# Staged loading of the second expert bias, and a shorter tile-table computation on the tensor engine

A Trainium2 kernel in raw Bass, reviewed for correctness before it was run.

## The reference

~~~python
import numpy as np
import jax
import jax.numpy as jnp
def _softmax(x, axis=-1):
    return jax.nn.softmax(x, axis=axis)
def _gelu(x):
    return jax.nn.gelu(x, approximate=True)
def _silu(x):
    return jax.nn.silu(x)
def _sigmoid(x):
    return jax.nn.sigmoid(x)
def _layernorm(x, axis=-1, eps=1e-05):
    m = jnp.mean(x, axis=axis, keepdims=True)
    v = jnp.var(x, axis=axis, keepdims=True)
    return (x - m) / jnp.sqrt(v + eps)
def _scatter_add(tgt, idx, src, axis=0):
    return tgt.at[idx].add(src)
def _segment_sum(src, seg, n):
    return jax.ops.segment_sum(src, seg, n)
kernel_name = 'mk_adj_ffn_d1_adj_r2_760814'
def setup_inputs(seed: int=0):
    np.random.seed(seed)
    _w = jnp.asarray
    def _rec_inputs():
        import jax
        import jax.numpy as jnp
        _gk = jax.random.key(seed)
        x = -0.0002928 + 1 * jax.random.normal(jax.random.fold_in(_gk, 1), (32, 256, 128), jnp.float32)
        _a = jax.random.bernoulli(jax.random.fold_in(_gk, 2), 0.0078125, (256, 256))
        adj = _a.astype(jnp.int32)
        return (x, adj)
    x, adj = _rec_inputs()
    def _L0_gnn_setup():
        import jax, jax.numpy as jnp
        import numpy as np
        NEG_BIG = -9000000000000000.0
        key = jax.random.key(seed)
        k1, k2, k3, k4 = jax.random.split(key, 4)
        bs, N, Fin, Fout = (8, 1024, 128, 128)
        x = jax.random.normal(k1, (bs, N, Fin), dtype=jnp.float32)
        adj = jax.random.randint(k2, (N, N), 0, 2, dtype=jnp.int32)
        W = jax.random.normal(k3, (Fin, Fout), dtype=jnp.float32) * (1.414 / np.sqrt(Fin))
        a = jax.random.normal(k4, (2 * Fout, 1), dtype=jnp.float32) * 0.1
        return {'x': x, 'adj': adj, 'W': W, 'a': a}
    _L0_gnn_all = _L0_gnn_setup()
    _L0_gnn_in = {k: v for k, v in _L0_gnn_all.items() if k in ('W', 'a')}
    del _L0_gnn_all
    def _L0_ffn_setup():
        import jax, jax.numpy as jnp
        import numpy as np
        D_IN, D_HID, D_OUT = (128, 256, 128)
        N_EXPERTS, TOP_K = (64, 2)
        B, S = (8, 2048)
        key = jax.random.key(seed)
        ks = jax.random.split(key, 8)
        scale_in = 1.0 / np.sqrt(D_IN)
        scale_hid = 1.0 / np.sqrt(D_HID)
        return {'x': jax.random.normal(ks[0], (B, S, D_IN), dtype=jnp.float32), 'Wr': jax.random.uniform(ks[1], (D_IN, N_EXPERTS), jnp.float32, -scale_in, scale_in), 'br': jax.random.uniform(ks[2], (N_EXPERTS,), jnp.float32, -scale_in, scale_in), 'W1': jax.random.uniform(ks[3], (N_EXPERTS, D_IN, D_HID), jnp.float32, -scale_in, scale_in), 'b1': jax.random.uniform(ks[4], (N_EXPERTS, D_HID), jnp.float32, -scale_in, scale_in), 'W2': jax.random.uniform(ks[5], (N_EXPERTS, D_HID, D_OUT), jnp.float32, -scale_hid, scale_hid), 'b2': jax.random.uniform(ks[6], (N_EXPERTS, D_OUT), jnp.float32, -scale_hid, scale_hid)}
    _L0_ffn_all = _L0_ffn_setup()
    _L0_ffn_in = {k: v for k, v in _L0_ffn_all.items() if k in ('Wr', 'br', 'W1', 'b1', 'W2', 'b2')}
    del _L0_ffn_all
    return {'x': x, 'adj': adj, 'L0_gnn_W': _L0_gnn_in['W'], 'L0_gnn_a': _L0_gnn_in['a'], 'L0_ffn_Wr': _L0_ffn_in['Wr'], 'L0_ffn_br': _L0_ffn_in['br'], 'L0_ffn_W1': _L0_ffn_in['W1'], 'L0_ffn_b1': _L0_ffn_in['b1'], 'L0_ffn_W2': _L0_ffn_in['W2'], 'L0_ffn_b2': _L0_ffn_in['b2']}
def reference(x, adj, L0_gnn_W, L0_gnn_a, L0_ffn_Wr, L0_ffn_br, L0_ffn_W1, L0_ffn_b1, L0_ffn_W2, L0_ffn_b2):
    import jax
    import jax.numpy as jnp
    def _L0_gnn_ref(x, adj, W, a):
        import jax, jax.numpy as jnp
        import numpy as np
        NEG_BIG = -9000000000000000.0
        alpha = 0.2
        h = jnp.matmul(x, W)
        Fout = h.shape[-1]
        a1, a2 = (a[:Fout, 0], a[Fout:, 0])
        s1 = jnp.einsum('bnf,f->bn', h, a1)
        s2 = jnp.einsum('bnf,f->bn', h, a2)
        e = jax.nn.leaky_relu(s1[:, :, None] + s2[:, None, :], negative_slope=alpha)
        attention = jnp.where(adj[None, :, :] > 0, e, NEG_BIG)
        attention = jax.nn.softmax(attention, axis=-1)
        h_prime = jnp.matmul(attention, h)
        return jax.nn.elu(h_prime)
    def _L0_ffn_ref(x, Wr, br, W1, b1, W2, b2):
        import jax, jax.numpy as jnp
        import numpy as np
        D_IN, D_HID, D_OUT = (128, 256, 128)
        N_EXPERTS, TOP_K = (64, 2)
        B, S = (8, 2048)
        Bx, Sx, D = x.shape
        xf = x.reshape(-1, D)
        T = xf.shape[0]
        E = Wr.shape[1]
        logits = xf @ Wr + br
        topk_logits, topk_idx = jax.lax.top_k(logits, TOP_K)
        gates = jax.nn.softmax(topk_logits, axis=1)
        combine = jnp.zeros((T, E), xf.dtype).at[jnp.arange(T)[:, None], topk_idx].add(gates)
        out = jnp.zeros((T, W2.shape[-1]), xf.dtype)
        for e in range(E):
            h = jax.nn.relu(xf @ W1[e] + b1[e])
            y = h @ W2[e] + b2[e]
            out = out + combine[:, e:e + 1] * y
        return out.reshape(Bx, Sx, -1)
    x = x + _L0_gnn_ref(_layernorm(x, axis=-1), adj, L0_gnn_W, L0_gnn_a)
    x = x + _L0_ffn_ref(_layernorm(x, axis=-1), L0_ffn_Wr, L0_ffn_br, L0_ffn_W1, L0_ffn_b1, L0_ffn_W2, L0_ffn_b2)
    return x
_drawn_inputs = setup_inputs
def setup_inputs(seed=0):
    import zlib
    import numpy as np
    out = dict(_drawn_inputs(seed))
    spreads = {}
    factors = {'L0_ffn_b1': 4.989, 'L0_ffn_b2': 2.886}
    for name, (base, spread) in spreads.items():
        noise = np.random.default_rng([zlib.crc32(name.encode()), seed]).standard_normal(out[name].shape)
        drawn = base * np.exp(spread * noise) if base else spread * noise
        out[name] = jnp.asarray(drawn.astype(out[name].dtype))
    for name, factor in factors.items():
        out[name] = (out[name] * factor).astype(out[name].dtype)
    return out
~~~

## The kernel before

This version passed the check below.

Parts that the change does not touch are left out, as marked.

~~~python
from contextlib import ExitStack
import concourse.bass as bass
import concourse.mybir as mybir
import numpy as np
F32, BF16, I32, U32 = mybir.dt.float32, mybir.dt.bfloat16, mybir.dt.int32, mybir.dt.uint32
ALU, ACT = mybir.AluOpType, mybir.ActivationFunctionType
P = 128
NG, NN, D = 32, 256, 128
T = NG * NN
NT = T // P
GT = NN // P
NE, HID, TOPK = 64, 256, 2
HC = HID // P
ROW = 132
HALF = T // 2
PAD_A, PAD_B = P, 2 * P
REG_A, REG_B = HALF + PAD_A, HALF + PAD_B
MID = NG // 2
TILES = TOPK * NT + NE
WB = HID + HC
EPS = 1e-5
ALPHA = 0.2
NEG_BIG = -9000000000000000.0
LAG_PROJECT, LAG_ATTEND, LAG_RESIDUAL, LAG_ROUTE = 1, 2, 3, 4
STEPS = NG + LAG_ROUTE
STEP_MID = MID + LAG_ROUTE
NR = 4
LOOPS = (range(LAG_ROUTE + NR, STEP_MID), range(STEP_MID + 1, STEP_MID + 9))
PLAN_TILES, PLAN_ROWS = 14, 27
W_PARTS = 8
X_FIRST = (0, 2, 5)
UN = 8
TURNS = TILES // UN
AHEAD = 3
NB = 4
CHUNKS = 8
def build(nc, x, adj, W, a, Wr, br, W1, b1, W2, b2, out):
    xs_a = nc.dram_tensor("early_rows", [NE * REG_A, ROW], F32, kind="Internal").ap()
    xs_b = nc.dram_tensor("late_rows", [NE * REG_B, ROW], F32, kind="Internal").ap()
    ys = nc.dram_tensor("expert_results", [TOPK * T, D], F32, kind="Internal").ap()
    x_v = x.rearrange("g (i p) d -> p (g i) d", p=P)
    out_v = out.rearrange("g (i p) d -> p (g i) d", p=P)
    ys_v = ys.rearrange("(k t p) d -> p k t d", k=TOPK, p=P)
    pads_a = xs_a.rearrange("(e r) w -> r e w", r=REG_A)[0:P, :, :]
    pads_b = xs_b.rearrange("(e r) w -> r e w", r=REG_B)[0:P, :, :]
    ctx = ExitStack()
    with ctx:
        def sb(name, shape, dt=F32):
            return ctx.enter_context(nc.sbuf_tensor(name, shape, dt))
        def ps(name, shape, dt=F32):
            return ctx.enter_context(nc.psum_tensor(name, shape, dt))
        def sem(name):
            return ctx.enter_context(nc.semaphore(name))
        x_all = sb("x_all", [P, NT, D])
        w1b = sb("w1b", [P, NE, WB])
        w2 = sb("w2", [P, NE, HC, D])
        b2b = sb("b2b", [P, NE * D])
        used = [0]
        def early(*shape, dt=F32, parts=P):
            n = int(np.prod(shape)) * mybir.dt.size(dt) // 4
            v = b2b[0:parts, used[0]:used[0] + n]
            used[0] += n
            if dt != F32:
                v = v.bitcast(dt)
            if len(shape) == 2:
                v = v.rearrange("p (a b) -> p a b", a=shape[0])
            return v
        xn = [early(GT, D) for _ in range(2)]
        xnT = [early(NN) for _ in range(2)]
        h = [early(GT, D + 1) for _ in range(2)]
        score = [early(GT, NN) for _ in range(2)]
        pT = [early(GT, NN) for _ in range(2)]
        elu = [early(GT, D) for _ in range(2)]
        xn2T = [early(NN) for _ in range(2)]
        pad = early(ROW)
        mask = early(GT, NN, dt=BF16)
        w_sb = early(D + 1)
        wT = early(D)
        a_sb = sb("a_sb", [P, 2])
        wa2 = sb("wa2", [P, 1])
        wa2b = early(P)
        wr_sb = early(NE)
        br_sb = early(NE, parts=1)
        b1_sb = early(HID, parts=NE)
        col = early(P)
        part = sb("part", [P, 1])
        ident = sb("ident", [P, P])
        identb = sb("identb", [P, P], BF16)
        before = sb("before", [P, P], BF16)
        upto = early(P, dt=BF16)
        onesb = early(P, dt=BF16)
        ones1 = early(P, parts=1)
        starts_a = early(2 * NE, parts=1)
        starts_b = early(2 * NE, parts=1)
        half = early(2, GT)
        b2_late = NE * D - (NR - 2) * GT * TOPK * ROW
        rows = [sb(f"rows{i}", [P, GT, TOPK, ROW]) for i in range(2)]
        rows += [b2b[:, b2_late + i * GT * TOPK * ROW:b2_late + (i + 1) * GT * TOPK * ROW]
                 .rearrange("p (i k w) -> p i k w", i=GT, k=TOPK) for i in range(NR - 2)]
        adj_sb = rows[0][:, 0:GT, :, 0:D].bitcast(I32)
# ... lines 101 to 120 left out
        left_f = early(NE, parts=1)
        left_i = early(NE, dt=I32, parts=1)
        left_src = early(NE, dt=I32, parts=1)
        end_col = sb("end_col", [NE, 2])
        start_col = sb("start_col", [NE, 2])
        n_f = sb("n_f", [NE, 2])
        n_i = sb("n_i", [NE, 2], I32)
        full_i = sb("full_i", [NE, 1], I32)
        rest_i = sb("rest_i", [NE, 1], I32)
        full = sb("full", [NE, 1])
        rest = sb("rest", [NE, 1])
        late_f = sb("late_f", [NE, 1])
        late_i = sb("late_i", [NE, 1], I32)
        late = sb("late", [NE, 1])
        ntb = sb("ntb", [NE, 1], BF16)
        tin = sb("tin", [NE, 1])
        tmid = sb("tmid", [NE, 1])
        tex = sb("tex", [NE, 1])
        row_a = sb("row_a", [NE, 1])
        row_b = sb("row_b", [NE, 1])
        tnum = sb("tnum", [NE, TILES])
        wide = sb("wide", [P, 2 * (P + WB + HC * P)])
        ge, gm, oh_a, oh_b, rv_a, rv_b = (wide[0:NE, i * TILES:(i + 1) * TILES] for i in range(6))
        ends = wide[:, 6 * TILES:6 * TILES + 2 * NE].rearrange("p (i e) -> p i e", i=2)
        onecol = sb("onecol", [P, 1])
        tile_e = sb("tile_e", [1, TILES], I32)
        tile_r = sb("tile_r", [1, TILES], I32)
        xin = [rows[0][:, i // TOPK, i % TOPK, :] for i in range(NB)]
        yout = [rows[1][:, i // TOPK, i % TOPK, 0:D] for i in range(NB)]
        ydest = [dest[i // NB][:, i % NB:i % NB + 1] for i in range(UN)]
        xT = [wide[:, i * P:(i + 1) * P] for i in range(2)]
        wbuf = [wide[:, 2 * P + i * HID:2 * P + (i + 1) * HID] for i in range(2)]
        bias = [negmax[0], negmax[1], den[0], den[1]]
        hT = [wide[:, 2 * (P + HID) + i * HC * P:2 * (P + HID) + (i + 1) * HC * P]
              .rearrange("p (c n) -> p c n", c=HC) for i in range(2)]
        assert used[0] <= b2_late
        bank = [ps(f"bank{i}", [P, 512]) for i in range(8)]
        ps_xT = bank[0][:, 0:NN]
        ps_h = bank[1][:, 0:GT * (D + 1)].rearrange("p (i d) -> p i d", i=GT)
        ps_z = bank[2][:, :].rearrange("p (i n) -> p i n", i=GT)
        ps_pT = bank[3][:, :].rearrange("p (i n) -> p i n", i=GT)
        ps_o = bank[4][:, 0:GT * D].rearrange("p (i d) -> p i d", i=GT)
        ps_rank = bank[5][:, 0:GT * NE].rearrange("p (i e) -> p i e", i=GT)
        ps_lg = bank[6][:, 0:GT * NE].rearrange("p (i e) -> p i e", i=GT)
        ps_x2T = bank[7][:, 0:NN]
        f_xT = [bank[0][:, 0:P], bank[1][:, 0:P]]
        f_h = [bank[2 + i][:, 0:HC * P].rearrange("p (c n) -> p c n", c=HC) for i in range(2)]
        f_y = [bank[4 + i][:, 0:D] for i in range(NB)]
        x_in = [sem(f"x_in{i}") for i in range(len(X_FIRST))]
        small_in, adj_in, w1_in, w2_in, b2_in = (sem(s) for s in ("small_in", "adj_in", "w1_in", "w2_in", "b2_in"))
        pads_out = sem("pads_out")
        iota_done, consts, pad_done, mask_pre, mask_done = (
# ... lines 173 to 202 left out
        def counts_of(engine, u, by=1):
# ... lines 204 to 208 left out
            return count
        def wait_tile(engine, sems, counts, k, apart=False):
            count = counts(k // NB)
            if apart:
# ... lines 213 to 220 left out
        def turns(engine, body):
            body(0, True, False)
            with engine.Fori(1, TURNS - 1, 1) as u:
                body(u, False, False)
            body(TURNS - 1, False, True)
        def word_of(engine, word, most):
            return nc.values_load(word, engines=(engine,), min_val=0, max_val=most,
# ... lines 228 to 260 left out
        def _(sp):
# ... lines 262 to 264 left out
            sp.dma_start(w_sb[:, 0:D], W).then_inc(small_in, 16)
            sp.dma_start(b1_sb, b1).then_inc(small_in, 16)
            sp.dma_start(x_all[:, 4:12, :], x_v[:, 4:12, :]).then_inc(x_in[1], 16)
            sp.dma_start(x_all[:, 12:NT, :], x_v[:, 12:NT, :]).then_inc(x_in[2], 16)
            sp.wait_ge(pad_done, 2)
            for pads in (pads_a, pads_b):
                sp.dma_start(pads, pad[:, None, :].to_broadcast([P, NE, ROW])).then_inc(pads_out, 16)
            for q in range(W_PARTS):
                e = slice(q * NE // W_PARTS, (q + 1) * NE // W_PARTS)
                sp.wait_ge(o_done, 2 * q + 1)
                sp.dma_start(w1b[:, e, 0:HID], W1[e].rearrange("e d n -> d e n")).then_inc(w1_in, 16)
                sp.wait_ge(o_done, 2 * q + 2)
                for c in range(HC):
                    sp.dma_start(w2[:, e, c, :], W2[e, c * P:(c + 1) * P, :].rearrange("e n d -> n e d"))\
                      .then_inc(w2_in, 16)
            sp.wait_ge(left_done, 1)
            sp.wait_ge(pads_out, 32)
            for i in range(NR):
                sp.wait_ge(scattered[i], GT * TOPK * 16 * MID // NR)
            with sp.Fori(0, NE, 1) as e:
                r = word_of(mybir.EngineType.SP, left_src[0:1, bass.ds(e, 1)], NE * REG_A - P)
                sp.dma_start(xs_b[bass.ds(e * REG_B + PAD_B - P, P), :], xs_a[bass.ds(r, P), :])\
                  .then_inc(copied, 16)
            sp.wait_ge(o_done, NG)
            sp.wait_ge(lg_done, NG)
            sp.wait_ge(x1_done, NG)
            sp.wait_ge(counted, 2)
            sp.wait_ge(dest_done, NG)
            b2_flat = b2.rearrange("e d -> (e d)")
            sp.dma_start(b2b[:, 0:b2_late], b2_flat[0:b2_late].partition_broadcast(P)).then_inc(b2_in, 16)
            for i in range(NR):
                sp.wait_ge(scattered[i], GT * TOPK * 16 * NG // NR)
            sp.dma_start(b2b[:, b2_late:], b2_flat[b2_late:].partition_broadcast(P)).then_inc(b2_in, 16)
            sp.wait_ge(table, 2)
            sp.wait_ge(copied, 16 * NE)
            def load(u, first, last):
                row = words_of(mybir.EngineType.SP, tile_r[0:1, bass.ds(u * UN, UN)], NE * (REG_A + REG_B) - P)
                counts = counts_of(sp, u)
                for k in range(UN):
                    r = row[k]
                    if not first or k >= NB:
                        wait_tile(sp, ydest_done, counts, k - NB, apart=True)
                    with sp.If(r < NE * REG_A):
                        sp.dma_start(xin[k % NB], xs_a[bass.ds(within(r, 0, NE * REG_A - P), P), :])\
                          .then_inc(xin_in[k % NB], 16)
                    with sp.Else():
                        sp.dma_start(xin[k % NB], xs_b[bass.ds(within(r - NE * REG_A, 0, NE * REG_B - P), P), :])\
                          .then_inc(xin_in[k % NB], 16)
            turns(sp, load)
            for k in range(NB):
                sp.wait_ge(y_out[k], 16 * TILES // NB)
            sp.wait_ge(fed[NB - 1], TILES // NB)
            res = w1b[:, :, :].rearrange("p e w -> p (e w)")[:, 0:TOPK * NT * D]\
                .rearrange("p (k t d) -> p k t d", k=TOPK, t=NT)
            for c in range(CHUNKS):
                t = slice(c * NT // CHUNKS, (c + 1) * NT // CHUNKS)
# ... lines 321 to 328 left out
        def _(pool):
            exact = dict(allow_small_or_imprecise_dtypes=True)
            pool.iota(col, pattern=[[1, P]], base=0, channel_multiplier=0, **exact).then_inc(iota_done, 1)
            pool.iota(part[:, :], pattern=[[0, 1]], base=0, channel_multiplier=1, **exact).then_inc(iota_done, 1)
            pool.iota(starts_a, pattern=[[0, 2], [REG_A, NE]], base=PAD_A, channel_multiplier=0,
                      **exact).then_inc(iota_done, 1)
# ... lines 335 to 338 left out
            pool.memset(half, -0.5).then_inc(iota_done, 1)
            pool.iota(tnum[:, :], pattern=[[1, TILES]], base=0, channel_multiplier=0, **exact)\
                .then_inc(iota_done, 1)
            pool.wait_ge(mask_pre, 1)
# ... lines 343 to 347 left out
            def body(n, p, late_half, done):
                if n_live := kinds(n):
                    wait_apart(pool, mom_done, done[0])
                    pool.tensor_scalar(veps[p % 2][:, n_live, :], mom[p % 2][:, n_live, :, 1], EPS, 1.0,
                                       ALU.add, ALU.mult).then_inc(veps_done, 1)
                    pool.wait_ge(veps_done, done[0])
                    pool.tensor_tensor(rstd[p % 2][:, n_live, :], veps[p % 2][:, n_live, :], half[:, n_live, :],
                                       ALU.pow).then_inc(rstd_done, 1)
                if live(n, LAG_ROUTE):
                    g, q = n - LAG_ROUTE, (p - LAG_ROUTE) % NR
                    if has(g, NR):
                        ready = held(pool, (g - q) * (GT * TOPK * 16 // NR))
                        wait_apart(pool, scattered[q], ready)
                        v = rows[q][:, :, :, D:D + 1].bitcast(I32)
                        pool.tensor_scalar(v, v, float(NR * NN), 0.0, ALU.add, ALU.add).then_inc(paid, 1)
                    named = held(pool, g + 1 + NR) if has(g, NR) else TOPK * NR
                    wait_apart(pool, dest_done, done[LAG_ROUTE])
# ... lines 365 to 373 left out
            def scatter(counts, k):
                wait_tile(pool, y_done, counts, k, apart=True)
                pool.indirect_dma_start(
                    out=ys, out_offset=bass.IndirectOffsetOnAxis(ap=ydest[k], axis=0),
                    in_=yout[k % NB], in_offset=None, bounds_check=TOPK * T - 1, oob_is_err=False,
                ).then_inc(y_out[k % NB], 16)
            with pool.Fori(0, TURNS, 1) as u:
# ... lines 381 to 384 left out
        def _(act):
# ... lines 386 to 390 left out
            def body(n, p, late_half, done):
# ... lines 392 to 427 left out
                if live(n, LAG_ATTEND):
                    q = (p + LAG_ATTEND) % 2
                    act.wait_ge(u_done, done[LAG_ATTEND])
                    nc.scalar.activation(elu[q], elu[q], ACT.Relu, bias=onecol[:, 0:1], scale=-1.0)\
                        .then_inc(um_done, 1)
                if live(n, 0):
# ... lines 434 to 437 left out
                                                   scale=rstd[p % 2][:, 0, i:i + 1])
                    ins.then_inc(xn_done, 1)
            steps(act, body)
            act.wait_ge(gate_sub, 1)
            nc.scalar.activation(gate_e[:, :], gate_s[:, :], ACT.Exp).then_inc(gate_exp, 1)
            def turn(u, first, last):
                counts = counts_of(act, u)
                for k in range(UN):
                    q = k % 2
                    wait_tile(act, hid_ps, counts, k)
                    for c in range(HC):
                        ins = nc.scalar.activation(hT[q][:, c, :], f_h[q][:, c, :], ACT.Relu,
                                                   bias=bias[k % NB][:, c:c + 1])
                    ins.then_inc(hid_done[k % NB], 1)
            turns(act, turn)
        @block.vector
        def _(dve):
            dve.wait_ge(iota_done, 2)
            nc.vector.tensor_scalar(ident[:, :], col, part[:, :], None, ALU.is_equal).then_inc(consts, 1)
            nc.vector.tensor_scalar(identb[:, :], col, part[:, :], None, ALU.is_equal).then_inc(consts, 1)
            nc.vector.tensor_scalar(before[:, :], col, part[:, :], None, ALU.is_gt).then_inc(consts, 1)
            nc.vector.tensor_scalar(upto, col, part[:, :], None, ALU.is_le).then_inc(consts, 1)
            nc.vector.memset(onesb, 1.0).then_inc(consts, 1)
            nc.vector.memset(ones1, 1.0).then_inc(consts, 1)
            nc.vector.memset(onecol[:, :], 1.0).then_inc(consts, 1)
            nc.vector.memset(pad[:, 0:D], 0.0).then_inc(pad_done, 1)
            dve.wait_ge(adj_in, 16 * GT)
            edge = score[0].rearrange("p i (b n) -> p i b n", b=2)
            for i in range(GT):
                ins = nc.vector.tensor_scalar(edge[:, i], adj_sb[:, i], 0.0, -1.0, ALU.is_gt, ALU.add)
            ins.then_inc(mask_pre, 1)
            dve.wait_ge(mask_pre, 1)
            nc.vector.tensor_scalar(mask[:, :, :], score[0], -NEG_BIG, None, ALU.mult).then_inc(mask_done, 1)
            dve.wait_ge(wT_ps, 1)
            nc.vector.tensor_copy(wT, ps_xT[:, 0:D]).then_inc(wT_sb, 1)
            dve.wait_ge(wa_ps, 1)
            nc.vector.tensor_scalar(w_sb[:, D:D + 1], ps_xT[:, D:D + 1], 1 - ALPHA, None, ALU.mult)\
                .then_inc(wa_sb, 1)
            nc.vector.tensor_scalar(wa2[:, :], ps_xT[:, D + 1:D + 2], ALPHA, None, ALU.mult).then_inc(wa_sb, 1)
            dve.wait_ge(wa_sb, 2)
            nc.vector.tensor_scalar(wa2b, onesb, wa2[:, :], None, ALU.mult).then_inc(setup, 1)
            def x_stats(m, q):
                if isinstance(m, int) and m in X_FIRST:
                    dve.wait_ge(x_in[X_FIRST.index(m)], 16)
                for i in range(GT):
                    ins = nc.vector.bn_stats(stats[q][:, 0, i, :], x_all[:, bass.ds(m * GT + i, 1), :])
                ins.then_inc(xstats_done, 1)
            def body(n, p, late_half, done):
                if live(n, LAG_ATTEND):
                    q = (p + LAG_ATTEND) % 2
                    wait_apart(dve, relu_done, done[LAG_ATTEND])
                    for i in range(GT):
                        ins = nc.vector.tensor_tensor_reduce(
                            out=score[q][:, i, :], in0=ps_z[:, i, :], in1=score[q][:, i, :],
                            scale=-1.0, scalar=3e38, op0=ALU.add, op1=ALU.min,
                            accum_out=negmax[q][:, i:i + 1])
                    ins.then_inc(score_done, 1)
# ... lines 495 to 551 left out
                if live(n, LAG_ROUTE):
                    dve.wait_ge(first_done, done[LAG_ROUTE])
                    for i in range(GT):
                        ins = nc.vector.scalar_tensor_tensor(
                            out=both[q][:, i, :], in0=col[:, 0:NE], scalar=topf[q][:, i, 1:2],
                            in1=first[q][:, i, :], op0=ALU.is_equal, op1=ALU.add)
                    ins.then_inc(both_done, 1)
                if live(n, LAG_ROUTE):
# ... lines 560 to 594 left out
            def half_counts():
# ... lines 596 to 606 left out
                nc.vector.scalar_tensor_tensor(out=left_src, in0=left_i, scalar=float(-P),
                                               in1=starts_a[:, 0:NE], op0=ALU.add, op1=ALU.add)\
                    .then_inc(left_done, 1)
            dve.wait_ge(b1_ps, 1)
            nc.vector.tensor_copy(w1b[:, :, HID:WB].rearrange("p e c -> p c e"),
                                  bank[0][:, 0:HC * NE].rearrange("p (c e) -> p c e", c=HC)).then_inc(b1_done, 1)
            dve.wait_ge(mask_done, 1)
            x_stats(0, 0)
            steps(dve, body)
            made = [0]
            def step(ins):
                made[0] += 1
                ins.then_inc(plan, 1)
                dve.wait_ge(plan, made[0])
            dve.wait_ge(counted, 2)
            nc.vector.tensor_copy(ends[:, 1, :], ps_rank[:, 0, :]).then_inc(ends_done, 1)
            step(nc.vector.tensor_scalar(start_col[:, 0:1], part[0:NE, :], float(REG_A), float(PAD_A),
                                         ALU.mult, ALU.add))
            step(nc.vector.tensor_scalar(start_col[:, 1:2], part[0:NE, :], float(REG_B), float(PAD_B),
                                         ALU.mult, ALU.add))
            dve.wait_ge(endT_done, 1)
            step(nc.vector.tensor_copy(end_col[:, :], bank[0][0:NE, 0:P + 1:P]))
            step(nc.vector.tensor_tensor(n_f[:, :], end_col[:, :], start_col[:, :], ALU.subtract))
            step(nc.vector.tensor_copy(n_i[:, :], n_f[:, :]))
            step(nc.vector.tensor_scalar(full_i[:, :], n_i[:, 0:1], 7, None, ALU.logical_shift_right))
            step(nc.vector.tensor_scalar(rest_i[:, :], n_i[:, 0:1], P - 1, None, ALU.bitwise_and))
            step(nc.vector.tensor_copy(full[:, :], full_i[:, :]))
            step(nc.vector.tensor_copy(rest[:, :], rest_i[:, :]))
            step(nc.vector.scalar_tensor_tensor(out=late_f[:, :], in0=n_f[:, 1:2], scalar=float(P - 1),
                                                in1=rest[:, :], op0=ALU.add, op1=ALU.add))
            step(nc.vector.tensor_copy(late_i[:, :], late_f[:, :]))
            step(nc.vector.tensor_scalar(late_i[:, :], late_i[:, :], 7, None, ALU.logical_shift_right))
            step(nc.vector.tensor_copy(late[:, :], late_i[:, :]))
            step(nc.vector.tensor_tensor(ntb[:, :], full[:, :], late[:, :], ALU.add))
            plan_tiles = made[0]
            dve.wait_ge(tin_ps, 1)
            step(nc.vector.tensor_copy(tin[:, :], bank[0][0:NE, 256:257]))
            step(nc.vector.tensor_tensor(tmid[:, :], tin[:, :], late[:, :], ALU.subtract))
            step(nc.vector.tensor_tensor(tex[:, :], tmid[:, :], full[:, :], ALU.subtract))
            step(nc.vector.tensor_tensor(row_a[:, :], start_col[:, 0:1], rest[:, :], ALU.add))
            step(nc.vector.scalar_tensor_tensor(out=row_a[:, :], in0=row_a[:, :], scalar=1.0 / P,
                                                in1=tex[:, :], op0=ALU.mult, op1=ALU.subtract))
            step(nc.vector.tensor_scalar(row_b[:, :], end_col[:, 1:2], float(NE * REG_A), 1.0 / P,
                                         ALU.add, ALU.mult))
            step(nc.vector.tensor_tensor(row_b[:, :], row_b[:, :], tin[:, :], ALU.subtract))
            step(nc.vector.tensor_scalar(ge, tnum[:, :], tex[:, :], None, ALU.is_ge))
            step(nc.vector.tensor_scalar(gm, tnum[:, :], tmid[:, :], None, ALU.is_ge))
            step(nc.vector.scalar_tensor_tensor(out=oh_a, in0=tnum[:, :], scalar=tmid[:, :],
                                                in1=ge, op0=ALU.is_lt, op1=ALU.mult))
            step(nc.vector.scalar_tensor_tensor(out=oh_b, in0=tnum[:, :], scalar=tin[:, :],
                                                in1=gm, op0=ALU.is_lt, op1=ALU.mult))
            step(nc.vector.scalar_tensor_tensor(out=rv_a, in0=tnum[:, :], scalar=row_a[:, :],
                                                in1=oh_a, op0=ALU.add, op1=ALU.mult))
            step(nc.vector.scalar_tensor_tensor(out=rv_b, in0=tnum[:, :], scalar=row_b[:, :],
                                                in1=oh_b, op0=ALU.add, op1=ALU.mult))
            assert (plan_tiles, made[0]) == (PLAN_TILES, PLAN_ROWS)
            dve.wait_ge(table_ps, 1)
            nc.vector.tensor_copy(tile_e[:, :], bank[1][0:1, 0:TILES]).then_inc(table, 1)
            nc.vector.tensor_scalar(tile_r[:, :], bank[1][0:1, 256:256 + TILES], float(P), None, ALU.mult)\
                .then_inc(table, 1)
            dve.wait_ge(kept_done, NG)
            nc.vector.tensor_tensor(gate_s[:, :], top_all[:, :, 1], top_all[:, :, 0], ALU.subtract)\
                .then_inc(gate_sub, 1)
            dve.wait_ge(table, 2)
            dve.wait_ge(w1_in, 16 * W_PARTS)
            def turned(k):
                nc.vector.tensor_copy(xT[k % 2], f_xT[k % 2])
                nc.vector.tensor_copy(ydest[k % UN], xin[k % NB][:, D:D + 1].bitcast(U32))\
                    .then_inc(ydest_done[k % NB], 1)
            def weights(e, k):
                nc.vector.tensor_copy(bias[k % NB][:, :], w1b[:, bass.ds(e, 1), HID:WB])
                nc.vector.tensor_copy(wbuf[k % 2], w1b[:, bass.ds(e, 1), 0:HID]).then_inc(fed[k % NB], 1)
            start = words_of(mybir.EngineType.DVE, tile_e[0:1, 0:AHEAD], NE - 1)
            for k in range(AHEAD):
                dve.wait_ge(x_turned[k], 1)
                turned(k)
                weights(start[k], k)
            dve.wait_ge(gate_exp, 1)
            nc.vector.tensor_scalar(gate_s[:, :], gate_e[:, :], 1.0, None, ALU.add).then_inc(gate_add, 1)
            dve.wait_ge(gate_add, 1)
            nc.vector.reciprocal(top_all[:, :, 0], gate_s[:, :]).then_inc(gate_rec, 1)
            dve.wait_ge(gate_rec, 1)
            nc.vector.tensor_tensor(top_all[:, :, 1], top_all[:, :, 0], gate_e[:, :], ALU.mult).then_inc(gates, 1)
            dve.wait_ge(b2_in, 32)
            def turn(u, first, last):
                counts = counts_of(dve, u)
                dma_counts = counts_of(dve, u, 16)
                for k in range(UN):
                    ahead = not last or k + AHEAD < UN
                    if ahead:
                        wait_tile(dve, x_turned, counts, k + AHEAD)
                        turned(k + AHEAD)
                    if k == 0:
                        e = words_of(mybir.EngineType.DVE,
                                     tile_e[0:1, bass.ds(u * UN, UN if last else UN + AHEAD)], NE - 1)
                    if ahead:
                        weights(e[k + AHEAD], k + AHEAD)
                    if not first or k >= NB:
                        wait_tile(dve, y_out, dma_counts, k - NB)
                    wait_tile(dve, y_ps, counts, k, apart=True)
                    nc.vector.tensor_tensor(yout[k % NB], f_y[k % NB],
                                            b2b[:, bass.ds(e[k] * D, D)], ALU.add).then_inc(y_done[k % NB], 1)
            turns(dve, turn)
            res = w1b[:, :, :].rearrange("p e w -> p (e w)")
            dve.wait_ge(gates, 1)
            per = NT // CHUNKS
            for c in range(CHUNKS):
                dve.wait_ge(ys_in[c], 16 * TOPK)
                for t in range(c * per, (c + 1) * per):
                    nc.vector.scalar_tensor_tensor(
                        out=x_all[:, t, :], in0=res[:, t * D:(t + 1) * D], scalar=top_all[:, t, 0:1],
                        in1=x_all[:, t, :], op0=ALU.mult, op1=ALU.add).then_inc(sum1_done, 1)
                for t in range(c * per, (c + 1) * per):
                    dve.wait_ge(sum1_done, t + 1)
                    nc.vector.scalar_tensor_tensor(
                        out=x_all[:, t, :], in0=res[:, (NT + t) * D:(NT + t + 1) * D],
                        scalar=top_all[:, t, 1:2], in1=x_all[:, t, :],
                        op0=ALU.mult, op1=ALU.add).then_inc(sum_done, 1)
        @block.tensor
        def _(pe):
            mm = nc.tensor.matmul
            pe.wait_ge(consts, 7)
            pe.wait_ge(small_in, 16 * 5)
            nc.tensor.transpose(ps_xT[:, 0:D], w_sb[:, 0:D], ident[:, :]).then_inc(wT_ps, 1)
            pe.wait_ge(wT_sb, 1)
            mm(ps_xT[:, D:D + 2], wT, a_sb[:, :], start=True, stop=True).then_inc(wa_ps, 1)
            pe.wait_ge(iota_done, 6)
            mm(bank[5][:, 0:GT * NE], ones1, starts_a, start=True, stop=True)
            pe.wait_ge(wa_sb, 2)
            for c in range(HC):
                ins = nc.tensor.transpose(bank[0][:, c * NE:(c + 1) * NE], b1_sb[:, c * P:(c + 1) * P],
                                          ident[0:NE, 0:NE])
            ins.then_inc(b1_ps, 1)
# ... lines 740 to 742 left out
            def count_after(q):
                more = dict(start=False, stop=True, skip_group_check=True)
                mm(ps_rank[:, 0, :], upto, both[q][:, 0, :], **more)
                mm(ps_rank[:, 0, :], onesb, both[q][:, 1, :], **more)
                return mm(ps_rank[:, 1, :], upto, both[q][:, 1, :], **more)
            def body(n, p, late_half, done):
                if live(n, LAG_ROUTE):
# ... lines 750 to 760 left out
                if live(n, LAG_ROUTE):
                    q = (p + LAG_ROUTE) % 2
                    pe.wait_ge(xn2T_done, done[LAG_ROUTE])
                    for i in range(GT):
                        mm(ps_lg[:, i, :], xn2T[q][:, i * P:(i + 1) * P], wr_sb, start=True, stop=False)
                        ins = mm(ps_lg[:, i, :], ones1, br_sb, start=False, stop=True)
                    ins.then_inc(lg_done, 1)
                if live(n, LAG_ATTEND):
# ... lines 769 to 775 left out
                if live(n, LAG_PROJECT):
                    q = (p + LAG_PROJECT) % 2
                    pe.wait_ge(xnT_done, done[LAG_PROJECT])
                    for i in range(GT):
                        ins = mm(ps_h[:, i, :], xnT[q][:, i * P:(i + 1) * P], w_sb, start=True, stop=True)
                    ins.then_inc(h_ps_done, 1)
                if live(n, LAG_PROJECT):
# ... lines 783 to 785 left out
                    for i in range(GT):
                        mm(ps_z[:, i, :], wa2b, xnT[q], start=True, stop=False)
                        ins = mm(ps_z[:, i, :], identb[:, :], mask[:, i, :], start=False, stop=True)
                    ins.then_inc(z_done, 1)
                if live(n, LAG_ATTEND):
# ... lines 791 to 794 left out
                    for i in range(GT):
                        for j in range(GT):
                            ins = mm(ps_o[:, i, :], pT[q][:, j, i * P:(i + 1) * P], h[q][:, j, 0:D],
                                     start=(j == 0), stop=(j == GT - 1))
                    ins.then_inc(o_done, 1)
                if live(n, LAG_ROUTE):
                    g, q = n - LAG_ROUTE, (p + LAG_ROUTE) % 2
                    pe.wait_ge(both_done, done[LAG_ROUTE])
                    if isinstance(n, int) and n == STEP_MID:
                        count_after(1 - q).then_inc(counted, 1)
                        pe.wait_ge(ends_done, 1)
                        mm(bank[5][:, 0:GT * NE], ones1, starts_b, start=True, stop=True)
                    elif has(g, 1):
                        count_after(1 - q)
                    more = dict(start=False, stop=True, skip_group_check=True)
                    mm(ps_rank[:, 0, :], before[:, :], both[q][:, 0, :], **more)
                    mm(ps_rank[:, 1, :], onesb, both[q][:, 0, :], **more)
                    mm(ps_rank[:, 1, :], before[:, :], both[q][:, 1, :], **more).then_inc(rank_done, 1)
            steps(pe, body)
            pe.wait_ge(dest_done, NG)
            count_after((NG - 1) % 2).then_inc(counted, 1)
            pe.wait_ge(ends_done, 2)
            for i in range(2):
                ins = nc.tensor.transpose(bank[0][0:NE, i * P:(i + 1) * P], ends[:, i, :], ident[:, :])
            ins.then_inc(endT_done, 1)
            pe.wait_ge(plan, PLAN_TILES)
            mm(bank[0][0:NE, 256:257], before[0:NE, 0:NE], ntb[:, :], start=True, stop=False)
            mm(bank[0][0:NE, 256:257], identb[0:NE, 0:NE], ntb[:, :], start=False, stop=True)\
                .then_inc(tin_ps, 1)
            pe.wait_ge(plan, PLAN_ROWS)
            mm(bank[1][0:1, 0:TILES], part[0:NE, :], oh_a, start=True, stop=False)
            mm(bank[1][0:1, 0:TILES], part[0:NE, :], oh_b, start=False, stop=True)
            mm(bank[1][0:1, 256:256 + TILES], onecol[0:NE, :], rv_a, start=True, stop=False)
            mm(bank[1][0:1, 256:256 + TILES], onecol[0:NE, :], rv_b, start=False, stop=True)\
                .then_inc(table_ps, 1)
            pe.wait_ge(table, 2)
            pe.wait_ge(w2_in, 16 * W_PARTS * HC)
            def to_turn(dma_counts, k):
                wait_tile(pe, xin_in, dma_counts, k)
                nc.tensor.transpose(f_xT[k % 2], xin[k % NB][:, 0:D], ident[:, :]).then_inc(x_turned[k % NB], 1)
            def hidden(counts, k):
                q = k % 2
                wait_tile(pe, fed, counts, k)
                for c in range(HC):
                    ins = mm(f_h[q][:, c, :], wbuf[q][:, c * P:(c + 1) * P], xT[q], start=True, stop=True)
                ins.then_inc(hid_ps[k % NB], 1)
            def turn(u, first, last):
                counts = counts_of(pe, u)
                dma_counts = counts_of(pe, u, 16)
                for k in range(UN):
                    if not last or k + 1 < UN:
                        hidden(counts, k + 1)
                    else:
                        wait_tile(pe, y_done, counts, k - NB)
                    if not last or k + 3 < UN:
                        to_turn(dma_counts, k + 3)
                    if k == 0:
                        e = words_of(mybir.EngineType.PE, tile_e[0:1, bass.ds(u * UN, UN)], NE - 1)
                    wait_tile(pe, hid_done, counts, k)
                    for c in range(HC):
                        ins = mm(f_y[k % NB], hT[k % 2][:, c, :], w2[:, bass.ds(e[k], 1), c, :],
                                 start=(c == 0), stop=(c == HC - 1))
                    ins.then_inc(y_ps[k % NB], 1)
# ... lines 858 to 862 left out
INS = ["x", "adj", "L0_gnn_W", "L0_gnn_a", "L0_ffn_Wr", "L0_ffn_br", "L0_ffn_W1", "L0_ffn_b1", "L0_ffn_W2",
       "L0_ffn_b2"]
def kernel(**inputs):
    import concourse.bacc as bacc
    from concourse.bass_utils import run_bass_kernel_spmd
    nc = bacc.Bacc("TRN2", target_bir_lowering=False, num_devices=1)
    arrays, args = {}, []
    for name in INS:
        arrays[name] = np.ascontiguousarray(inputs[name])
        args.append(nc.dram_tensor(name, arrays[name].shape, mybir.dt.from_np(arrays[name].dtype),
                                   kind="ExternalInput").ap())
    out = nc.dram_tensor("out", (NG, NN, D), F32, kind="ExternalOutput").ap()
# ... lines 875 to 877 left out
~~~

## The change

The replicated bias `b2b` shares its SBUF with buffers of the first phase, so the change loads it in three pieces instead of two. The piece under the attention buffers goes out as soon as the last attention product is done, without waiting for residual and routing work. The tile table is also made cheaper: the early and late one-hots and row values are added on the vector engine. Two single matmuls, one of them in bf16, then replace two accumulating fp32 pairs.

~~~diff
--- before.py
+++ after.py
@@ -25,9 +25,9 @@
 STEPS = NG + LAG_ROUTE
 STEP_MID = MID + LAG_ROUTE
 NR = 4
 LOOPS = (range(LAG_ROUTE + NR, STEP_MID), range(STEP_MID + 1, STEP_MID + 9))
-PLAN_TILES, PLAN_ROWS = 14, 27
+PLAN_TILES, PLAN_ROWS = 14, 29
 W_PARTS = 8
 X_FIRST = (0, 2, 5)
 UN = 8
 TURNS = TILES // UN
@@ -69,8 +69,9 @@
         xnT = [early(NN) for _ in range(2)]
         h = [early(GT, D + 1) for _ in range(2)]
         score = [early(GT, NN) for _ in range(2)]
         pT = [early(GT, NN) for _ in range(2)]
+        b2_mid = used[0]
         elu = [early(GT, D) for _ in range(2)]
         xn2T = [early(NN) for _ in range(2)]
         pad = early(ROW)
         mask = early(GT, NN, dt=BF16)
@@ -140,8 +141,10 @@
         row_b = sb("row_b", [NE, 1])
         tnum = sb("tnum", [NE, TILES])
         wide = sb("wide", [P, 2 * (P + WB + HC * P)])
         ge, gm, oh_a, oh_b, rv_a, rv_b = (wide[0:NE, i * TILES:(i + 1) * TILES] for i in range(6))
+        partb = sb("partb", [P, 1], BF16)
+        oh_sum = ge.bitcast(BF16)[:, 0:TILES]
         ends = wide[:, 6 * TILES:6 * TILES + 2 * NE].rearrange("p (i e) -> p i e", i=2)
         onecol = sb("onecol", [P, 1])
         tile_e = sb("tile_e", [1, TILES], I32)
         tile_r = sb("tile_r", [1, TILES], I32)
@@ -284,18 +287,21 @@
             with sp.Fori(0, NE, 1) as e:
                 r = word_of(mybir.EngineType.SP, left_src[0:1, bass.ds(e, 1)], NE * REG_A - P)
                 sp.dma_start(xs_b[bass.ds(e * REG_B + PAD_B - P, P), :], xs_a[bass.ds(r, P), :])\
                   .then_inc(copied, 16)
+            b2_flat = b2.rearrange("e d -> (e d)")
+            def load_b2(start, stop):
+                sp.dma_start(b2b[:, start:stop], b2_flat[start:stop].partition_broadcast(P)).then_inc(b2_in, 16)
             sp.wait_ge(o_done, NG)
+            load_b2(0, b2_mid)
             sp.wait_ge(lg_done, NG)
             sp.wait_ge(x1_done, NG)
             sp.wait_ge(counted, 2)
             sp.wait_ge(dest_done, NG)
-            b2_flat = b2.rearrange("e d -> (e d)")
-            sp.dma_start(b2b[:, 0:b2_late], b2_flat[0:b2_late].partition_broadcast(P)).then_inc(b2_in, 16)
+            load_b2(b2_mid, b2_late)
             for i in range(NR):
                 sp.wait_ge(scattered[i], GT * TOPK * 16 * NG // NR)
-            sp.dma_start(b2b[:, b2_late:], b2_flat[b2_late:].partition_broadcast(P)).then_inc(b2_in, 16)
+            load_b2(b2_late, NE * D)
             sp.wait_ge(table, 2)
             sp.wait_ge(copied, 16 * NE)
             def load(u, first, last):
                 row = words_of(mybir.EngineType.SP, tile_r[0:1, bass.ds(u * UN, UN)], NE * (REG_A + REG_B) - P)
@@ -457,8 +463,9 @@
             nc.vector.tensor_scalar(identb[:, :], col, part[:, :], None, ALU.is_equal).then_inc(consts, 1)
             nc.vector.tensor_scalar(before[:, :], col, part[:, :], None, ALU.is_gt).then_inc(consts, 1)
             nc.vector.tensor_scalar(upto, col, part[:, :], None, ALU.is_le).then_inc(consts, 1)
             nc.vector.memset(onesb, 1.0).then_inc(consts, 1)
+            nc.vector.tensor_copy(partb[:, :], part[:, :])
             nc.vector.memset(ones1, 1.0).then_inc(consts, 1)
             nc.vector.memset(onecol[:, :], 1.0).then_inc(consts, 1)
             nc.vector.memset(pad[:, 0:D], 0.0).then_inc(pad_done, 1)
             dve.wait_ge(adj_in, 16 * GT)
@@ -658,8 +665,10 @@
             step(nc.vector.scalar_tensor_tensor(out=rv_a, in0=tnum[:, :], scalar=row_a[:, :],
                                                 in1=oh_a, op0=ALU.add, op1=ALU.mult))
             step(nc.vector.scalar_tensor_tensor(out=rv_b, in0=tnum[:, :], scalar=row_b[:, :],
                                                 in1=oh_b, op0=ALU.add, op1=ALU.mult))
+            step(nc.vector.tensor_tensor(rv_a, rv_a, rv_b, ALU.add))
+            step(nc.vector.tensor_tensor(oh_sum, oh_a, oh_b, ALU.add))
             assert (plan_tiles, made[0]) == (PLAN_TILES, PLAN_ROWS)
             dve.wait_ge(table_ps, 1)
             nc.vector.tensor_copy(tile_e[:, :], bank[1][0:1, 0:TILES]).then_inc(table, 1)
             nc.vector.tensor_scalar(tile_r[:, :], bank[1][0:1, 256:256 + TILES], float(P), None, ALU.mult)\
@@ -686,9 +695,9 @@
             dve.wait_ge(gate_add, 1)
             nc.vector.reciprocal(top_all[:, :, 0], gate_s[:, :]).then_inc(gate_rec, 1)
             dve.wait_ge(gate_rec, 1)
             nc.vector.tensor_tensor(top_all[:, :, 1], top_all[:, :, 0], gate_e[:, :], ALU.mult).then_inc(gates, 1)
-            dve.wait_ge(b2_in, 32)
+            dve.wait_ge(b2_in, 16 * 3)
             def turn(u, first, last):
                 counts = counts_of(dve, u)
                 dma_counts = counts_of(dve, u, 16)
                 for k in range(UN):
@@ -821,12 +830,10 @@
             mm(bank[0][0:NE, 256:257], before[0:NE, 0:NE], ntb[:, :], start=True, stop=False)
             mm(bank[0][0:NE, 256:257], identb[0:NE, 0:NE], ntb[:, :], start=False, stop=True)\
                 .then_inc(tin_ps, 1)
             pe.wait_ge(plan, PLAN_ROWS)
-            mm(bank[1][0:1, 0:TILES], part[0:NE, :], oh_a, start=True, stop=False)
-            mm(bank[1][0:1, 0:TILES], part[0:NE, :], oh_b, start=False, stop=True)
-            mm(bank[1][0:1, 256:256 + TILES], onecol[0:NE, :], rv_a, start=True, stop=False)
-            mm(bank[1][0:1, 256:256 + TILES], onecol[0:NE, :], rv_b, start=False, stop=True)\
+            mm(bank[1][0:1, 0:TILES], partb[0:NE, :], oh_sum, start=True, stop=True)
+            mm(bank[1][0:1, 256:256 + TILES], onecol[0:NE, :], rv_a, start=True, stop=True)\
                 .then_inc(table_ps, 1)
             pe.wait_ge(table, 2)
             pe.wait_ge(w2_in, 16 * W_PARTS * HC)
             def to_turn(dma_counts, k):
~~~

## The check

The check is the build for the chip, then a run in the instruction-level simulator with its race detector on. The run must end, and the outputs must be finite and agree with the reference within bounds. The ways it can end:

A. it passes
B. a data race: two accesses to the same memory (SBUF, PSUM or DRAM) that nothing orders, a PSUM bank conflict among them
C. a semaphore race: a wait that different increments can meet, or an increment or clear that is not ordered with a wait and can change what the wait sees
D. deadlock or hang: instructions wait on each other for ever, whether the build finds the cycle, the simulator stops, or the run times out
E. NaN or inf turns up in an output or on the way
F. wrong values: finite, but they differ from the reference by more than the check allows
G. a read of memory that was never written or still holds another tile's data, or an access out of bounds
H. the build refuses the kernel: no space, an operand or instruction that the hardware rules do not allow, or a check of the builder such as low-precision accumulation
I. the chip stops the program with an error

## The review, before the run

**First bias piece against attention buffers (least trusted).** `load_b2(0, b2_mid)` now follows only `sp.wait_ge(o_done, NG)`.
- `b2_mid` is taken after `xn`, `xnT`, `h`, `score` and `pT`: 512 + 512 + 516 + 1024 + 1024 = 3588 words. `elu`, `xn2T`, `pad`, `mask`, `w_sb`, `col` and the routing constants lie above it and keep the later waits.
- `b2_late` is 8192 - 1056 = 7136, so the pieces are contiguous and disjoint.
- `o_done` rises once per graph on the last `ps_o` matmul, so NG means graph 31's product is finished. That product reads `pT` and `h`. Earlier in PE order come the `ps_h` and `ps_z` matmuls that read `xnT`.
- `score` must be exponentiated and transposed before `pT` exists, so ACT and DVE accesses to it come before `o_done` through PE's own waits.
- ELU work after `o_done` uses `elu[q]` in the visible line `nc.scalar.activation(elu[q], elu[q], ACT.Relu, ...)`. Routing uses `both`, `first`, `topf` and `rows`.
- The residual and second-norm code is left out. A scratch use of `h`, `score` or `xn` there would race with the DMA. Nothing visible suggests one.

**`b2_in` counts.** Three DMAs add 48, and the only visible wait is now `dve.wait_ge(b2_in, 16 * 3)`. It waits for the full total, so no partial completion can satisfy it. SP's other waits keep their order, and nothing needed by the waits ahead of the last `load_b2` depends on `b2_in`, so there is no new cycle. The last piece still waits for every `scattered[i]`, which protects `rows[2]` and `rows[3]`.

**Plan counts.** Fourteen steps run up to `ntb`. From `tin` to `rv_b` there are thirteen, giving 27, and two additions make 29. `PLAN_ROWS` is 29 and the assertion agrees. PE waits for 29 before reading `rv_a` and `oh_sum`.

**`oh_sum` over `ge`.** `ge` is last read by the `oh_a` step, whose `plan` increment DVE awaits. `oh_sum` is written five steps later. The bitcast gives 384 bf16 columns, of which the first 192 are used; they lie inside `ge` and do not touch `oh_a` or `oh_b`. The in-place `rv_a` addition also comes after both producers were awaited. The later reuse of `wide` as `xT` comes after `table_ps`, which the last table matmul raises.

**`partb`.** The copy has no increment, but it precedes the `ones1` and `onecol` memsets on DVE. PE waits `consts >= 7`, and the seven increments are unchanged. `part` is ready because `dve.wait_ge(iota_done, 2)` stands before it. No DVE instruction reads `partb`.

**Matmul operands.** `partb[0:NE, :]` is bf16 [64, 1] and `oh_sum` is bf16 [64, 192]. The output is one fp32 row of 192. The other product stays fp32 on both sides.

**PSUM.** Both groups sit in `bank[1]` at columns 0:192 and 256:448. The second `start=True` clears written-bits but not data, as the Trainium skill's "PSUM — Partial Sum Buffer" page states. The first group is already closed, as it was before the change.

**Numerics.** `oh_a` covers [tex, tmid) and `oh_b` covers [tmid, tin), so their sum is 0 or 1. Expert numbers to 63, and all of `partb` to 127, are exact in bf16. At most one of `rv_a` and `rv_b` is nonzero per element, so the sum is exact. The row products stay in fp32.

**Build.** `partb` holds two bytes per partition. The large tensors already take about 206 KiB of the 208 KiB usable, so space is tight. `ntb` is an existing bf16 [.., 1] tensor followed by fp32 ones, so alignment is not new. `tensor_tensor` with fp32 inputs and a bf16 output already occurs for `ntb`.

Chances: A 78, B 12, C 1, D 2, E 1, F 2, G 1, H 3, I 0.

Forecast: A

## The result

The version passed the check.

## Which parts matter

Each of these was run through the same check:

- the change without its part at lines 293 to 461 (from `b2_flat = b2.rearrange("e d -> (e d)")`) of the kernel before: read memory that it had not written, or went out of bounds ("RuntimeError: Attempt to read data for sbuf tensor partb (id: 70) accessed memory that's uninitialized")
- the change without its part at lines 690 to 828 (from `dve.wait_ge(b2_in, 32)`) of the kernel before: produced NaN or inf ("NonfiniteError: late_rows has 16896 nan elements, 100%")

## Why

The version passed with the race detector on, so the detector found no unordered pair of accesses in that run. The two runs with a part left out test the table path. Neither stops on the early bias load.

**First bias piece.** `load_b2(0, b2_mid)` overwrites `xn`, `xnT`, `h`, `score` and `pT`, which fill words 0 to 3587 of `b2b`. It follows `sp.wait_ge(o_done, NG)`. The `ps_o` products read `pT` and `h`, and the increment sits on the last of them, so the value NG means graph 31's `ps_o` products have finished with both. The projection products that read `xnT` stand earlier in PE order.

`elu`, `xn2T`, `col` and `wr_sb` are still needed after `o_done`. They lie above `b2_mid`, in the piece that keeps all the old waits. If `b2_mid` were taken after the `elu` line, the DMA could overwrite buffers that ACT still uses in `nc.scalar.activation(elu[q], elu[q], ACT.Relu, ...)` (not run). Some readers of the early buffers are in left-out lines. For those, only the pass speaks.

**`b2_in`.** Three DMAs give 48, and `dve.wait_ge(b2_in, 16 * 3)` asks for all of it. The Trainium skill's "DMA: Bandwidth & Descriptors" page says that increments of DMAs in flight together can fill one another's counts, so 32 would not prove that any particular two had landed. The run without lines 690 to 828 restored 32, but its error names `late_rows`, not the bias. The effect of 32 alone is not run.

**`partb`.** Its only writer is `nc.vector.tensor_copy(partb[:, :], part[:, :])`. Without the change's part at lines 293 to 461, which holds that copy, the simulator reported an uninitialised read of `partb`. The copy carries no increment. It stands before the `ones1` and `onecol` memsets, whose increments PE needs for `pe.wait_ge(consts, 7)`, and long before step 29 of `plan`.

**The sum and the single matmul belong together.** `nc.vector.tensor_tensor(rv_a, rv_a, rv_b, ALU.add)` puts the late rows into `rv_a`. Without lines 690 to 828 the old pair of matmuls returns, and `rv_b` is added a second time. Every late tile's row number is then doubled.

Late rows start at `NE * REG_A` = 64 × 4224 = 270336. For expert 0 with local row r, doubling leaves 270336 + 2r after the subtraction in `load`. For r below 1920 that row is inside expert 62's region, which starts at 62 × 4352 = 269824. The run reported "late_rows has 16896 nan elements, 100%", and 16896 = 128 × 132 is exactly one tile load, all of it unwritten rows. The doubling is read from the code, since the message does not name it. `part` with `oh_a` and `oh_b` would still give correct expert numbers in that mix.

**Plan counts and reuse of `ge`.** Fourteen steps, thirteen more and two additions make 29, which both the assertion and `pe.wait_ge(plan, PLAN_ROWS)` use. Leaving 27 would fail the assertion at build (not run). `oh_sum` fills half of `ge`, whose last reader is the `oh_a` step. `step` makes DVE wait for each result, so the overwrite comes later.

**Numbers.** The intervals [tex, tmid) and [tmid, tin) do not overlap, so `oh_sum` is 0 or 1. Integers to 127 are exact in bf16. Row products stay fp32.

The evidence does not settle whether the change is faster, or how much slack the early load has.

## On a chip

The early bias DMA depends on semaphores, not timing, so by the printed lines it should hold on a chip, but some readers of those buffers are in left-out lines and no chip run is shown. The "VectorE: DVE Perf Modes" page says that a same-engine read directly after a write can see stale data on silicon and that a semaphore between the two removes this; the new `rv_a` and `oh_sum` steps have one through `step`. Whether the earlier load saves any time rests on nothing shown.

## The review in hindsight

The forecast was right. The deciding steps were the layout sum to 3588, with `elu` and the routing buffers placed above `b2_mid`, and the observation that `o_done` sits on the last product reading `pT` and `h`. The review also noted that the `partb` copy has no increment of its own and closed that with the later `consts` increments. The left-out run confirms that this copy is the only initialiser.

One question was not raised and was not needed for this version. The review showed that at most one of `rv_a` and `rv_b` is nonzero, but did not ask what happens if the summed `rv_a` meets the old second matmul. By the code, that pairing explains how one left-out run broke. The delivered code has both halves, so the forecast did not depend on it.

## What to carry to other kernels

When a sum moves from PSUM accumulation to an in-place add on another engine, check that the old second term is gone from the matmul group: the left-out run kept both and loaded a tile of unwritten rows. When a matmul gets a new low-precision operand, find every writer of it and the semaphore that covers each; without the copy, `partb` was read uninitialised. When a DMA is split, recompute every wait on its semaphore, and let a wait that needs all the pieces ask for the new total, because a smaller count on a semaphore shared by transfers in flight together does not say which transfer has landed.
